# A change to a kernel

A Trainium2 kernel in raw Bass for eight cores. Each change is traced through the code before it is run; then its result is given, and at the end why.

## The inputs

From the reference program:

~~~python
kernel_name = 'mk_rec_standalone_d1_rec_r8_54cc5c'
~~~

The reference program's inputs, by name, type and shape, before any split over the cores:

~~~text
r_emb: float32 [2048, 320]
L0_rec_bn_weight: float32 [320]
L0_rec_bn_bias: float32 [320]
L0_rec_bn_mean: float32 [320]
L0_rec_bn_var: float32 [320]
L0_rec_se_w1: float32 [5, 40]
L0_rec_se_w2: float32 [40, 5]
L0_rec_w_bl: float32 [8, 8]
L0_rec_d_w1: float32 [1024, 12480]
L0_rec_d_b1: float32 [1024]
L0_rec_d_w2: float32 [512, 1024]
L0_rec_d_b2: float32 [512]
L0_rec_d_w3: float32 [1, 512]
L0_rec_d_b3: float32 [1]
~~~

## The kernel

This version passes the check below.

~~~python
import concourse.bass as bass
from concourse import mybir
CORES = 8
BATCH, FIELDS, EMB = 2048, 40, 8
ROWS = FIELDS * EMB
HID1, HID2, RED = 1024, 512, 5
BN_EPS = 1e-5
P = 128
HALF = P // 2
NB = BATCH // CORES
BTILES = NB // P
BANK = 512
HALVES = HID1 // BANK
GROUP = HALF // EMB
PHASES = 2
ROT = GROUP
KT2 = HID1 // P
PER_BANK = BANK // P
PARTS = 2
BLOCKS = [(0, 1), (2, 3), (4, 4), (1, 3), (3, 2)]
NATURAL = 3
LEFT = [(0, 1), (0, 2), (3, 2)]
LEFT_RUNS = [(1, 1, 0, 1), (0, 0, 0, 2), (1, 2, 1, 2), (0, 3, 2, 1)]
SPLIT_ROTATION = (0, 1)
CROSS = [(0, 1), (0, 2), (0, 4), (1, 3), (2, 2)]
def within_tiles():
    mine = [[("step", dl, ((ph, g), (ph, g + 1))) for dl in (1, 2, 3) for g in (0, 2)] + [("four", ph)]
            for ph in range(PHASES)]
    mixed = [("rest",)] + [("step", dl, ((0, 4), (1, 4))) for dl in (1, 2, 3)]
    return [mine[0], mixed + mine[1]]
def feature_tiles():
    tiles = []
    for ph, within in enumerate(within_tiles()):
        for c in range(ROT):
            tiles += [("cross", ph, c, j, blk) for j, blk in CROSS]
            share = -(-len(within) // (ROT - c)) if c or ph else 0
            tiles += within[:share]
            within = within[share:]
    return tiles
TILES = feature_tiles()
NT = len(TILES)
BN_COLS, WBL_COLS, MASK_COLS, SE1_COLS = 4 * len(BLOCKS), EMB, P, NATURAL * RED
HEAD = BN_COLS + WBL_COLS + MASK_COLS + SE1_COLS
WARM_UP = 10
FIRST, SECOND, THIRD, STACK = 0, 32, 64, 96
W_RAW = 6
W_RING = 4
P_RING = 4
LEFT_RING = 4
WITHIN_RING = 6
SPLIT = 3
W2_STEP = 76
W2_ROTATION = 6
BN_ORDER = [0, 1, 2, 4, 3]
SQUEEZE_AT, EXCITE_AT = 4, 8
def build():
    f32, f32r = mybir.dt.float32, mybir.dt.float32r
    ALU, ACT = mybir.AluOpType, mybir.ActivationFunctionType
    from contextlib import ExitStack
    nc = bass.Bass("TRN2", target_bir_lowering=False)
    def arg(name, shape):
        return nc.dram_tensor(name, shape, f32, kind="ExternalInput").ap()
    x_rows = arg("x_rows", (P, len(BLOCKS), NB))
    head_rows = arg("head_rows", (P, HEAD))
    identity = arg("identity", (P, P))
    se2_cols = arg("se2_cols", (RED, NATURAL * P))
    w1 = arg("w1", (NT, P, HID1))
    b1 = arg("b1", (1, HID1))
    w2 = arg("w2", (P, KT2, HID2))
    b2 = arg("b2", (1, HID2))
    w3 = arg("w3", (1, HID2))
    b3 = arg("b3", (1, 1))
    out = nc.dram_tensor("out", (BTILES, P, 1), f32, kind="ExternalOutput").ap()
    ctx = ExitStack()
    def sb(name, shape, dt=f32):
        return ctx.enter_context(nc.sbuf_tensor(name, shape, dt))
    def sem(name):
        return ctx.enter_context(nc.semaphore(name))
    wraw = sb("wraw", [P, W_RAW, HID1])
    whi = sb("whi", [P, W_RING, HID1], f32r)
    wlo = sb("wlo", [P, W_RING, HID1], f32r)
    praw = sb("praw", [P, P_RING, NB])
    phi = sb("phi", [P, P_RING, NB], f32r)
    plo = sb("plo", [P, P_RING, NB], f32r)
    v_tab = sb("v_tab", [P, PHASES, len(BLOCKS), NB])
    t_tab = sb("t_tab", [P, PHASES, NATURAL, NB])
    t_twice = sb("t_twice", [P, PHASES, 2, 2, NB])
    left = sb("left", [P, LEFT_RING, len(LEFT), NB])
    within = sb("within", [P, WITHIN_RING, 2, NB])
    w2raw = sb("w2raw", [P, KT2, HID2])
    w2hi = sb("w2hi", [P, KT2, HID2], f32r)
    w2lo = sb("w2lo", [P, KT2, HID2], f32r)
    h1 = sb("h1", [P, BTILES, HID1])
    h1hi = sb("h1hi", [P, BTILES, HALVES, BANK], f32r)
    h1lo = sb("h1lo", [P, BTILES, HALVES, BANK], f32r)
    b1s = sb("b1s", [P, HID1])
    b2s = sb("b2s", [P, HID2])
    w3s = sb("w3s", [P, HID2])
    b3s = sb("b3s", [P, 1])
    head = sb("head", [P, HEAD])
    bn = head[:, 0:BN_COLS].rearrange("p (k n) -> p k n", k=len(BLOCKS))
    wbl = head[:, BN_COLS:BN_COLS + WBL_COLS]
    mask = head[:, BN_COLS + WBL_COLS:HEAD - SE1_COLS]
    se1 = head[:, HEAD - SE1_COLS:HEAD].rearrange("p (k r) -> p k r", k=NATURAL)
    bn_work = sb("bn_work", [P, 6, len(BLOCKS)])
    diag = sb("diag", [P, P])
    idle = sb("idle", [P, BANK], mybir.dt.bfloat16)
    ident = sb("ident", [P, P])
    se2 = sb("se2", [RED, NATURAL * P])
    squeezed = sb("squeezed", [RED, NB])
    squeezed_parts = sb("squeezed_parts", [STACK, NB], f32r)
    se2_parts = sb("se2_parts", [STACK, NATURAL * P], f32r)
    y = sb("y", [P, BTILES, PARTS])
    y_bias = sb("y_bias", [P, BTILES])
    y_out = sb("y_out", [P, BTILES])
    warm = sb("warm", [1, 2])
    bank = ctx.enter_context(nc.psum_tensor("bank", [P, 8, BANK], f32))
    def h1_bank(bt, half):
        return bank[:, HALVES * bt + half, :]
    SMALL = HALVES * BTILES
    SQUEEZE = SMALL + NATURAL
    def turned_bank(half):
        return bank[:, SMALL + half, :]
    def h2_bank(bt, part):
        return h1_bank(0, 0) if bt and part else bank[:, SMALL + HALVES + bt, :]
    def h2_row(bt):
        return wraw[:, bt, 0:HID2]
    head_in, se_in, ident_in, tail_in, w2_in = (sem(n) for n in ("head_in", "se_in", "ident_in", "tail_in", "w2_in"))
    x_in = [sem(f"x_in{part}") for part in range(2)]
    warm_set, idle_set = sem("warm_set"), sem("idle_set")
    bn_step, bn_root, centred, scaled, diag_ready = (sem(n) for n in ("bn_step", "bn_root", "centred", "scaled", "diag_ready"))
    v_ready = [sem(f"v_ready{blk}") for blk in range(len(BLOCKS))]
    t_psum, t_ready = sem("t_psum"), sem("t_ready")
    squeeze_psum, squeeze_done, gate_psum, gated = (sem(n) for n in ("squeeze_psum", "squeeze_done", "gate_psum", "gated"))
    parts_cleared, squeeze_hi, squeeze_lo = sem("parts_cleared"), sem("squeeze_hi"), sem("squeeze_lo")
    right_in = sem("right_in")
    twice_in = [sem(f"twice_in{ph}") for ph in range(PHASES)]
    left_in = [sem(f"left_in{s}") for s in range(LEFT_RING)]
    within_in = [sem(f"within_in{s}") for s in range(WITHIN_RING)]
    w_in = [sem(f"w_in{s}") for s in range(W_RAW)]
    products, p_hi, p_lo = sem("products"), sem("p_hi"), sem("p_lo")
    w_hi, w_lo = sem("w_hi"), sem("w_lo")
    tile_done = sem("tile_done")
    w2_hi, w2_lo = sem("w2_hi"), sem("w2_lo")
    h1_psum, h1_ready, h1_turned, h1_hi, h1_lo = (sem(n) for n in ("h1_psum", "h1_ready", "h1_turned", "h1_hi", "h1_lo"))
    h2_psum, h2_biased, y_sum, y_biased, y_ready = (sem(n) for n in ("h2_psum", "h2_biased", "y_sum", "y_biased", "y_ready"))
    out_done = sem("out_done")
    crosses = {}
    withins = []
    for n, tile in enumerate(TILES):
        if tile[0] == "cross":
            crosses.setdefault((tile[1], tile[2]), []).append(n)
        else:
            withins.append(n)
    rotations = sorted(crosses)
    def left_dmas(ph, c):
        return 3 if c == 0 else 8 if (ph, c) == SPLIT_ROTATION else 4
    def within_dmas(tile):
        return 4 if tile[0] == "rest" else 8
    def left_slot(ph, c):
        return rotations.index((ph, c)) % LEFT_RING
    def left_count(ph, c):
        at = rotations.index((ph, c))
        return 16 * sum(left_dmas(*r) for r in rotations[at % LEFT_RING:at + 1:LEFT_RING])
    def within_slot(n):
        return withins.index(n) % WITHIN_RING
    def within_count(n):
        at = withins.index(n)
        return 16 * sum(within_dmas(TILES[m]) for m in withins[at % WITHIN_RING:at + 1:WITHIN_RING])
    def rows_of(n):
        return HALF if TILES[n][0] == "rest" else P
    def operands(n):
        tile, rows = TILES[n], rows_of(n)
        if tile[0] == "cross":
            _, ph, c, j, blk = tile
            if c == 0 and j == 0:
                t = t_tab[:, ph, 0, :] if n else bank[:, SMALL, 0:NB]
            else:
                t = left[:, left_slot(ph, c), j, :]
            return t, v_tab[:, ph, blk, :]
        return within[0:rows, within_slot(n), 0, :], within[0:rows, within_slot(n), 1, :]
    def group_rows(tab, ph, g, r0, rows):
        p0 = g % 2 * HALF + r0
        return tab[p0:p0 + rows, ph, g // 2, :]
    with ctx, nc.Block() as block:
        @block.sync
        def _(sp):
            def load_right():
                for blk in range(NATURAL, len(BLOCKS)):
                    for h, g in enumerate(BLOCKS[blk]):
                        sp.dma_start(v_tab[h * HALF:(h + 1) * HALF, 1, blk, :],
                                     group_rows(v_tab, 1, g, 0, HALF)).then_inc(right_in, 16)
            def load_twice(ph):
                for copy in range(2):
                    for odd in range(2):
                        sp.dma_start(t_twice[copy * HALF:(copy + 1) * HALF, ph, :, odd, :],
                                     t_tab[odd * HALF:(odd + 1) * HALF, ph, 0:2, :]).then_inc(twice_in[ph], 16)
            def load_left(ph, c):
                slot, signal = left_slot(ph, c), left_in[left_slot(ph, c)]
                at = rotations.index((ph, c))
                if at >= LEFT_RING:
                    sp.wait_ge(products, crosses[rotations[at - LEFT_RING]][-1] + 1)
                for h, g, j, n in LEFT_RUNS[1:] if c == 0 else LEFT_RUNS:
                    if c == 0:
                        runs = [(0, group_rows(t_tab, ph, g, 0, HALF))]
                        n, j = (1, 1) if (h, g) == (0, 0) else (n, j)
                    elif (ph, c) == SPLIT_ROTATION:
                        runs = [(0, group_rows(t_tab, ph, g, c * EMB, HALF - c * EMB)),
                                (HALF - c * EMB, group_rows(t_tab, ph, g, 0, c * EMB))]
                    else:
                        runs = [(0, t_twice[c * EMB:c * EMB + HALF, ph, g // 2, g % 2, :])]
                    for r0, src in runs:
                        rows = src.shape[0]
                        dst = left[h * HALF + r0:h * HALF + r0 + rows, slot, j:j + n, :]
                        sp.dma_start(dst, src.unsqueeze(1).to_broadcast([rows, n, NB])).then_inc(signal, 16)
            def load_within(n):
                slot, at, tile = within_slot(n), withins.index(n), TILES[n]
                signal = within_in[slot]
                if at >= WITHIN_RING:
                    sp.wait_ge(products, withins[at - WITHIN_RING] + 1)
                def move(side, p0, rows, ph, g, r0):
                    sp.dma_start(within[p0:p0 + rows, slot, side, :],
                                 group_rows((t_tab, v_tab)[side], ph, g, r0, rows)).then_inc(signal, 16)
                if tile[0] == "step":
                    straight = HALF - EMB * tile[1]
                    for h, (ph, g) in enumerate(tile[2]):
                        move(0, h * HALF, straight, ph, g, 0)
                        move(0, h * HALF + straight, HALF - straight, ph, g, 0)
                        move(1, h * HALF, straight, ph, g, HALF - straight)
                        move(1, h * HALF + straight, HALF - straight, ph, g, straight)
                else:
                    quarters = [(tile[1], g) for g in range(4)] if tile[0] == "four" else [(ph, 4) for ph in range(PHASES)]
                    for q, (ph, g) in enumerate(quarters):
                        move(0, q * HALF // 2, HALF // 2, ph, g, 0)
                        move(1, q * HALF // 2, HALF // 2, ph, g, HALF // 2)
            sp.dma_start(head[:], head_rows).then_inc(head_in, 16)
            sp.dma_start(v_tab[:, 0, 0:2, :], x_rows[:, 0:2, :]).then_inc(x_in[0], 16)
            sp.dma_start(v_tab[:, 0, 2:, :], x_rows[:, 2:, :]).then_inc(x_in[1], 16)
            sp.dma_start(se2[:], se2_cols).then_inc(se_in, 16)
            sp.wait_ge(t_ready, 2)
            load_left(0, 0)
            load_left(0, 1)
            load_twice(0)
            sp.wait_ge(twice_in[0], 64)
            sp.wait_ge(t_ready, NATURAL)
            sp.wait_ge(v_ready[0], 1)
            sp.wait_ge(v_ready[1], 1)
            sp.wait_ge(v_ready[2], 1)
            for n, tile in enumerate(TILES):
                if tile[0] != "cross":
                    load_within(n)
                elif crosses[tile[1], tile[2]][0] == n and (tile[1], tile[2]) > SPLIT_ROTATION:
                    _, ph, c, _, _ = tile
                    if (ph, c) == (1, 0):
                        sp.wait_ge(twice_in[1], 64)
                    load_left(ph, c)
                    at = rotations.index((ph, c))
                    if (ph, c) == (0, ROT - 2):
                        sp.wait_ge(gated, 2 * NATURAL)
                        load_right()
                        load_twice(1)
                    if (ph, c) == (1, 0):
                        sp.dma_start(ident[:], identity).then_inc(ident_in, 16)
                        sp.dma_start(b1s[:], b1.to_broadcast([P, HID1])).then_inc(tail_in, 16)
                        sp.dma_start(b2s[:], b2.to_broadcast([P, HID2])).then_inc(tail_in, 16)
                        sp.dma_start(w3s[:], w3.to_broadcast([P, HID2])).then_inc(tail_in, 16)
                        sp.dma_start(b3s[:], b3.to_broadcast([P, 1])).then_inc(tail_in, 16)
                    if W2_ROTATION <= at < W2_ROTATION + KT2:
                        k = at - W2_ROTATION
                        sp.dma_start(w2raw[:, k, :], w2[:, k, :]).then_inc(w2_in, 16)
            for bt in range(BTILES):
                sp.wait_ge(y_ready, bt + 1)
                sp.dma_start(out[bt], y_out[:, bt:bt + 1]).then_inc(out_done, 16)
            sp.wait_ge(out_done, 16 * BTILES)
        @block.gpsimd
        def _(pool):
            for n in range(NT):
                ahead = min(W_RAW, 3 + n // 4)
                if n >= ahead:
                    pool.wait_ge(w_lo, n - ahead + 1)
                pool.dma_start(wraw[:, n % W_RAW, :], w1[n]).then_inc(w_in[n % W_RAW], 16)
        @block.scalar
        def _(act):
            def round_w(n):
                act.wait_ge(w_in[n % W_RAW], 16 * (n // W_RAW + 1))
                if n >= W_RING:
                    act.wait_ge(tile_done, n - W_RING + 1)
                nc.scalar.activation(whi[:, n % W_RING, :], wraw[:, n % W_RAW, :], ACT.Copy).then_inc(w_hi, 1)
            def round_feature(n):
                act.wait_ge(products, n + 1)
                if n >= P_RING:
                    act.wait_ge(tile_done, n - P_RING + 1)
                rows = rows_of(n)
                nc.scalar.activation(phi[0:rows, n % P_RING, :], praw[0:rows, n % P_RING, :], ACT.Copy).then_inc(p_hi, 1)
            def copy_t(blk):
                act.wait_ge(t_psum, blk + 1)
                nc.scalar.activation(t_tab[:, 0, blk, :], bank[:, SMALL + blk, 0:NB], ACT.Copy).then_inc(t_ready, 1)
            def normalize(blk):
                act.wait_ge(centred, BN_ORDER.index(blk) + 1)
                act.wait_ge(scaled, 1)
                x = v_tab[:, 0, blk, :]
                nc.scalar.activation(x, x, ACT.Identity, scale=bn_work[:, 5, blk:blk + 1],
                                     bias=bn[:, blk, 1:2]).then_inc(v_ready[blk], 1)
            act.wait_ge(warm_set, 1)
            nc.scalar.activation(warm[:, 1:2], warm[:, 0:1], ACT.Sqrt)
            act.wait_ge(bn_step, 1)
            nc.scalar.activation(bn_work[:, 1, :], bn_work[:, 0, :], ACT.Sqrt).then_inc(bn_root, 1)
            round_w(0)
            normalize(2)
            act.wait_ge(products, 1)
            copy_t(0)
            copy_t(1)
            round_w(1)
            normalize(4)
            round_feature(1)
            copy_t(2)
            normalize(3)
            for n in range(2, NT):
                round_w(n)
                round_feature(n)
                if n == SQUEEZE_AT + 1:
                    act.wait_ge(parts_cleared, 2)
                    act.wait_ge(se_in, 16)
                    for at in (FIRST, SECOND):
                        nc.scalar.activation(se2_parts[at:at + RED, :], se2[:], ACT.Copy).then_inc(squeeze_hi, 1)
                    act.wait_ge(squeeze_done, 1)
                    for at in (FIRST, THIRD):
                        nc.scalar.activation(squeezed_parts[at:at + RED, :], squeezed[:], ACT.Copy).then_inc(squeeze_hi, 1)
                if n == W2_STEP - 1:
                    nc.scalar.activation(warm[:, 1:2], warm[:, 0:1], ACT.Sigmoid)
                if 0 <= n - W2_STEP < KT2:
                    k = n - W2_STEP
                    if k == 0:
                        act.wait_ge(w2_in, 16 * KT2)
                    nc.scalar.activation(w2hi[:, k, :], w2raw[:, k, :], ACT.Copy).then_inc(w2_hi, 1)
            for bt in range(BTILES):
                for half in range(HALVES):
                    act.wait_ge(h1_turned, HALVES * bt + half + 1)
                    nc.scalar.activation(h1hi[:, bt, half, :], turned_bank(half), ACT.Relu).then_inc(h1_hi, 1)
            for bt in range(BTILES):
                act.wait_ge(y_biased, bt + 1)
                act.wait_ge(y_sum, PARTS * (bt + 1))
                nc.scalar.activation(y_out[:, bt:bt + 1], y[:, bt, 1:2], ACT.Sigmoid, bias=y_bias[:, bt:bt + 1]).then_inc(y_ready, 1)
        @block.vector
        def _(dve):
            def product(n):
                tile, rows = TILES[n], rows_of(n)
                if tile[0] == "cross":
                    _, ph, c, j, blk = tile
                    if c == 0 and j == 0:
                        if n == 0:
                            dve.wait_ge(t_psum, 1)
                        elif ph == 0:
                            dve.wait_ge(t_ready, 1)
                    else:
                        dve.wait_ge(left_in[left_slot(ph, c)], left_count(ph, c))
                    if ph == 0:
                        dve.wait_ge(v_ready[blk], 1)
                    elif blk >= NATURAL:
                        dve.wait_ge(right_in, 64)
                else:
                    dve.wait_ge(within_in[within_slot(n)], within_count(n))
                if n >= P_RING:
                    dve.wait_ge(p_lo, n - P_RING + 1)
                a, b = operands(n)
                nc.vector.tensor_tensor(praw[0:rows, n % P_RING, :], a, b, ALU.mult).then_inc(products, 1)
            def split_w(n):
                dve.wait_ge(w_hi, n + 1)
                nc.vector.tensor_tensor(wlo[:, n % W_RING, :], wraw[:, n % W_RAW, :], whi[:, n % W_RING, :].bitcast(f32),
                                        ALU.subtract).then_inc(w_lo, 1)
            def split_feature(n):
                rows, slot = rows_of(n), n % P_RING
                dve.wait_ge(p_hi, n + 1)
                dst = phi[HALF:P, slot, :] if rows == HALF else plo[:, slot, :]
                nc.vector.tensor_tensor(dst, praw[0:rows, slot, :], phi[0:rows, slot, :].bitcast(f32),
                                        ALU.subtract).then_inc(p_lo, 1)
            def squeeze():
                dve.wait_ge(squeeze_psum, 1)
                nc.vector.tensor_scalar(squeezed[:], bank[0:RED, SQUEEZE, 0:NB], 1.0 / EMB, 0.0, ALU.mult, ALU.max)\
                    .then_inc(squeeze_done, 1)
            def split_squeeze():
                dve.wait_ge(squeeze_hi, 4)
                nc.vector.tensor_tensor(se2_parts[THIRD:THIRD + RED, :], se2[:], se2_parts[FIRST:FIRST + RED, :].bitcast(f32),
                                        ALU.subtract).then_inc(squeeze_lo, 1)
                nc.vector.tensor_tensor(squeezed_parts[SECOND:SECOND + RED, :], squeezed[:],
                                        squeezed_parts[FIRST:FIRST + RED, :].bitcast(f32), ALU.subtract).then_inc(squeeze_lo, 1)
            def gate(blk):
                dve.wait_ge(gate_psum, blk + 1)
                for tab in (v_tab, t_tab):
                    nc.vector.scalar_tensor_tensor(tab[:, 1, blk, :], bank[:, SMALL + blk, 0:NB], 0.0, tab[:, 0, blk, :],
                                                   ALU.max, ALU.mult).then_inc(gated, 1)
            var_eps, root, inv, sq, corr, scale = (bn_work[:, i, :] for i in range(6))
            nc.vector.memset(idle[:], 0.0).then_inc(idle_set, 1)
            nc.vector.memset(warm[:], 1.0).then_inc(warm_set, 1)
            nc.vector.memset(squeezed_parts[:].bitcast(f32), 0.0).then_inc(parts_cleared, 1)
            nc.vector.memset(se2_parts[:].bitcast(f32), 0.0).then_inc(parts_cleared, 1)
            def centre(blk):
                x = v_tab[:, 0, blk, :]
                nc.vector.tensor_scalar(x, x, bn[:, blk, 2:3], bn[:, blk, 0:1], ALU.subtract, ALU.mult).then_inc(centred, 1)
            def normalize(blk):
                x = v_tab[:, 0, blk, :]
                nc.vector.tensor_scalar(x, x, scale[:, blk:blk + 1], bn[:, blk, 1:2], ALU.mult, ALU.add).then_inc(v_ready[blk], 1)
            dve.wait_ge(head_in, 16)
            nc.vector.tensor_scalar(var_eps, bn[:, :, 3], BN_EPS, None, ALU.add).then_inc(bn_step, 1)
            nc.vector.tensor_tensor(diag[:].rearrange("p (i d) -> p i d", d=EMB),
                                    mask.rearrange("p (i d) -> p i d", d=EMB),
                                    wbl.unsqueeze(1).to_broadcast([P, P // EMB, EMB]), ALU.mult).then_inc(diag_ready, 1)
            dve.wait_ge(bn_root, 1)
            nc.vector.reciprocal(inv, root).then_inc(bn_step, 1)
            dve.wait_ge(bn_step, 2)
            nc.vector.tensor_tensor(sq, inv, var_eps, ALU.mult).then_inc(bn_step, 1)
            dve.wait_ge(x_in[0], 16)
            centre(0)
            dve.wait_ge(bn_step, 3)
            nc.vector.scalar_tensor_tensor(corr, sq, -0.5, inv, ALU.mult, ALU.mult).then_inc(bn_step, 1)
            centre(1)
            dve.wait_ge(bn_step, 4)
            nc.vector.scalar_tensor_tensor(scale, corr, 1.5, inv, ALU.add, ALU.mult).then_inc(scaled, 1)
            dve.wait_ge(scaled, 1)
            dve.wait_ge(centred, 2)
            normalize(0)
            normalize(1)
            dve.wait_ge(x_in[1], 16)
            centre(2)
            dve.wait_ge(v_ready[TILES[0][4]], 1)
            dve.wait_ge(t_psum, 1)
            nc.vector.tensor_tensor(phi[:, 0, :], *operands(0), ALU.mult).then_inc(p_hi, 1)
            product(0)
            centre(4)
            dve.wait_ge(products, 1)
            split_feature(0)
            split_w(0)
            product(1)
            for n in range(1, NT):
                if 1 < n < NT - 1:
                    product(n + 1)
                split_w(n)
                split_feature(n)
                if n == 1:
                    centre(3)
                    product(2)
                if n == SQUEEZE_AT:
                    squeeze()
                if n == SQUEEZE_AT + 2:
                    split_squeeze()
                if EXCITE_AT < n <= EXCITE_AT + NATURAL:
                    gate(n - EXCITE_AT - 1)
                if 0 <= n - W2_STEP < KT2:
                    k = n - W2_STEP
                    dve.wait_ge(w2_hi, k + 1)
                    nc.vector.tensor_tensor(w2lo[:, k, :], w2raw[:, k, :], w2hi[:, k, :].bitcast(f32),
                                            ALU.subtract).then_inc(w2_lo, 1)
            dve.wait_ge(tail_in, 64)
            for bt in range(BTILES):
                for half in range(HALVES):
                    cols = slice(half * BANK, (half + 1) * BANK)
                    dve.wait_ge(h1_psum, HALVES * bt + half + 1)
                    nc.vector.tensor_tensor(h1[:, bt, cols], h1_bank(bt, half), b1s[:, cols], ALU.add).then_inc(h1_ready, 1)
                for half in range(HALVES):
                    dve.wait_ge(h1_hi, HALVES * bt + half + 1)
                    nc.vector.scalar_tensor_tensor(h1lo[:, bt, half, :], turned_bank(half), 0.0,
                                                   h1hi[:, bt, half, :].bitcast(f32), ALU.max, ALU.subtract).then_inc(h1_lo, 1)
            for bt in range(BTILES):
                for part in range(PARTS):
                    cols = slice(part * HID2 // PARTS, (part + 1) * HID2 // PARTS)
                    row = h2_row(bt)[:, cols]
                    at = PARTS * bt + part
                    dve.wait_ge(h2_psum, at + 1)
                    nc.vector.tensor_tensor(row, h2_bank(bt, part)[:, cols], b2s[:, cols], ALU.add).then_inc(h2_biased, 1)
                    dve.wait_ge(h2_biased, at + 1)
                    nc.vector.scalar_tensor_tensor(row, row, 0.0, w3s[:, cols], ALU.max, ALU.mult,
                                                   accum_out=y[:, bt, part:part + 1]).then_inc(y_sum, 1)
                    if part == 0:
                        dve.wait_ge(y_sum, at + 1)
                        nc.vector.tensor_tensor(y_bias[:, bt:bt + 1], y[:, bt, 0:1], b3s[:], ALU.add).then_inc(y_biased, 1)
        @block.tensor
        def _(pe):
            def squeeze(blk):
                pe.wait_ge(v_ready[blk], 1)
                rows = HALF if blk == NATURAL - 1 else P
                return nc.tensor.matmul(bank[0:RED, SQUEEZE, 0:NB], se1[0:rows, blk, :], v_tab[0:rows, 0, blk, :],
                                        start=blk == 0, stop=blk == NATURAL - 1)
            def excite():
                pe.wait_ge(squeeze_lo, 2)
                pe.wait_ge(t_ready, NATURAL)
                for blk in range(NATURAL):
                    nc.tensor.matmul(bank[:, SMALL + blk, 0:NB], se2_parts[:, blk * P:(blk + 1) * P], squeezed_parts[:],
                                     start=True, stop=True).then_inc(gate_psum, 1)
            def layer1_first():
                cols = [slice(bt * P, (bt + 1) * P) for bt in range(BTILES)]
                def products(p_part, w_part, start):
                    for bt in range(BTILES):
                        for h in range(HALVES):
                            last = nc.tensor.matmul(h1_bank(bt, h), p_part[:, 0, cols[bt]], w_part[:, 0, h * BANK:(h + 1) * BANK],
                                                    start=start, stop=False)
                    return last
                products(phi, whi, True)
                pe.wait_ge(p_lo, 1)
                products(plo, whi, False)
                pe.wait_ge(w_lo, 1)
                return products(phi, wlo, False)
            def layer1(n, bt):
                slot, ws = n % P_RING, n % W_RING
                cols = slice(bt * P, (bt + 1) * P)
                whole, lo = phi[:, slot, cols], plo[:, slot, cols]
                final = n == NT - 1
                w = [[part[:, ws, h * BANK:(h + 1) * BANK] for h in range(HALVES)] for part in (whi, wlo)]
                if rows_of(n) == HALF:
                    for h in range(HALVES):
                        nc.tensor.matmul(h1_bank(bt, h), whole, w[0][h], start=False, stop=False)
                    for h in range(HALVES):
                        last = nc.tensor.matmul(h1_bank(bt, h), phi[0:HALF, slot, cols], wlo[0:HALF, ws, h * BANK:(h + 1) * BANK],
                                                start=False, stop=False)
                    return last
                if final:
                    for h in range(HALVES):
                        nc.tensor.matmul(h1_bank(bt, h), whole, w[0][h], start=False, stop=False)
                        nc.tensor.matmul(h1_bank(bt, h), whole, w[1][h], start=False, stop=False)
                        last = nc.tensor.matmul(h1_bank(bt, h), lo, w[0][h], start=False, stop=True)
                        last.then_inc(h1_psum, 1)
                    return None
                for h in range(HALVES):
                    nc.tensor.matmul(h1_bank(bt, h), whole, w[0][h], start=False, stop=False)
                pe.wait_ge(w_lo, n + 1)
                for h in range(HALVES):
                    nc.tensor.matmul(h1_bank(bt, h), whole, w[1][h], start=False, stop=False)
                pe.wait_ge(p_lo, n + 1)
                for h in range(HALVES):
                    last = nc.tensor.matmul(h1_bank(bt, h), lo, w[0][h], start=False, stop=False)
                return last
            def tile_ready(n):
                pe.wait_ge(w_hi, n + 1)
                pe.wait_ge(p_hi, n + 1)
                if rows_of(n) == HALF or n == NT - 1:
                    pe.wait_ge(w_lo, n + 1)
                    pe.wait_ge(p_lo, n + 1)
            def turn(bt):
                pe.wait_ge(ident_in, 16)
                for half in range(HALVES):
                    pe.wait_ge(h1_ready, HALVES * bt + half + 1)
                    if bt:
                        pe.wait_ge(h1_lo, HALVES * (bt - 1) + half + 1)
                    for q in range(PER_BANK):
                        k = half * PER_BANK + q
                        last = nc.tensor.transpose(turned_bank(half)[:, q * P:(q + 1) * P], h1[:, bt, k * P:(k + 1) * P], ident[:])
                    last.then_inc(h1_turned, 1)
            def layer2(bt, half, part, cols):
                pe.wait_ge(h1_lo, HALVES * bt + half + 1)
                for q in range(PER_BANK):
                    k = half * PER_BANK + q
                    hi, lo = (part[:, bt, half, q * P:(q + 1) * P] for part in (h1hi, h1lo))
                    dst = h2_bank(bt, part)[:, cols]
                    nc.tensor.matmul(dst, hi, w2hi[:, k, cols], start=k == 0, stop=False)
                    nc.tensor.matmul(dst, hi, w2lo[:, k, cols], start=False, stop=False)
                    last = nc.tensor.matmul(dst, lo, w2hi[:, k, cols], start=False, stop=k == KT2 - 1)
                return last
            def project(blk):
                pe.wait_ge(v_ready[blk], 1)
                nc.tensor.matmul(bank[:, SMALL + blk, 0:NB], diag[:], v_tab[:, 0, blk, :], start=True, stop=True).then_inc(t_psum, 1)
            pe.wait_ge(idle_set, 1)
            for _ in range(WARM_UP):
                nc.tensor.matmul(bank[:, SQUEEZE, :], idle[:, 0:P], idle[:], start=True, stop=True)
            pe.wait_ge(diag_ready, 1)
            project(0)
            project(1)
            squeeze(0)
            squeeze(1)
            for n in range(NT - SPLIT):
                tile_ready(n)
                if n:
                    layer1(n, 0)
                    layer1(n, 1).then_inc(tile_done, 1)
                else:
                    layer1_first().then_inc(tile_done, 1)
                    project(2)
                    squeeze(2).then_inc(squeeze_psum, 1)
                if n == EXCITE_AT:
                    excite()
            for n in range(NT - SPLIT, NT):
                tile_ready(n)
                layer1(n, 0)
            pe.wait_ge(w2_lo, KT2)
            pe.wait_ge(gated, 2 * NATURAL)
            for n in range(NT - SPLIT, NT):
                if n == NT - 1:
                    turn(0)
                layer1(n, 1)
            whole = slice(0, HID2)
            layer2(0, 0, 0, whole)
            turn(1)
            layer2(0, 1, 0, whole).then_inc(h2_psum, PARTS)
            for part in range(PARTS):
                cols = slice(part * HID2 // PARTS, (part + 1) * HID2 // PARTS)
                for half in range(HALVES):
                    last = layer2(1, half, part, cols)
                last.then_inc(h2_psum, 1)
    return nc
def feature_columns():
    import itertools
    import numpy as np
    pair = {p: n for n, p in enumerate(itertools.combinations(range(FIELDS), 2))}
    def columns(phase, i, j):
        first = ((0 if phase else len(pair)) + pair[i, j]) * EMB
        return list(range(first, first + EMB))
    order = []
    for tile in TILES:
        rows = []
        if tile[0] == "cross":
            _, phase, c, j, blk = tile
            for h in range(2):
                for r in range(GROUP):
                    rows += columns(phase, GROUP * LEFT[j][h] + (r + c) % GROUP, GROUP * BLOCKS[blk][h] + r)
        elif tile[0] == "step":
            delta = tile[1]
            for phase, g in tile[2]:
                for r in range(GROUP - delta):
                    rows += columns(phase, GROUP * g + r, GROUP * g + r + delta)
                for r in range(delta):
                    rows += columns(phase, GROUP * g + r, GROUP * g + r + GROUP - delta)
        else:
            for phase, g in ([(tile[1], g) for g in range(4)] if tile[0] == "four" else [(ph, 4) for ph in range(PHASES)]):
                for r in range(GROUP // 2):
                    rows += columns(phase, GROUP * g + r, GROUP * g + r + GROUP // 2)
            if tile[0] == "rest":
                rows = rows + rows
        order.append(rows)
    return np.array(order)
def kernel(**inputs):
    import numpy as np
    from concourse.bass_utils import run_bass_kernel_spmd
    def get(name):
        return np.asarray(inputs["L0_rec_" + name])
    def by_block(a):
        groups = a.reshape(-1, HALF, a.shape[1])
        return groups[np.array(BLOCKS)].reshape(len(BLOCKS), P, -1).transpose(1, 0, 2)
    bn = np.stack([get("bn_weight"), get("bn_bias"), get("bn_mean"), get("bn_var")], axis=1)
    field_of = np.arange(P) // EMB
    shared = {
        "head_rows": np.concatenate([by_block(bn).reshape(P, BN_COLS),
                                     np.tile(get("w_bl").T, (P // EMB, 1)),
                                     (field_of[:, None] == field_of[None, :]).astype(np.float32),
                                     by_block(np.repeat(get("se_w1").T, EMB, axis=0))[:, 0:NATURAL].reshape(P, SE1_COLS)], axis=1),
        "identity": np.eye(P, dtype=np.float32),
        "se2_cols": by_block(np.repeat(get("se_w2"), EMB, axis=0))[:, 0:NATURAL].transpose(2, 1, 0).reshape(RED, NATURAL * P),
        "w1": get("d_w1").T[feature_columns()],
        "b1": get("d_b1").reshape(1, HID1),
        "w2": get("d_w2").T.reshape(KT2, P, HID2).transpose(1, 0, 2),
        "b2": get("d_b2").reshape(1, HID2),
        "w3": get("d_w3").reshape(1, HID2),
        "b3": get("d_b3").reshape(1, 1),
    }
    shared = {n: np.ascontiguousarray(a) for n, a in shared.items()}
    xT = np.asarray(inputs["r_emb"]).T
    in_maps = [dict(shared, x_rows=np.ascontiguousarray(by_block(xT[:, c * NB:(c + 1) * NB]))) for c in range(CORES)]
    ran = run_bass_kernel_spmd(build(), in_maps, core_ids=list(range(CORES)))
    return np.concatenate([ran.results[c]["out"].reshape(NB, 1) for c in range(CORES)])
~~~

## The check

Each version is built for the chip and then run in the instruction-level simulator with its race detector on. The run must end, and the outputs must be finite and agree with the reference within bounds. A version can fail by a data race, a semaphore race, a deadlock, NaN or inf, wrong values, a read of memory that it has not written, or a refusal by the build. The simulator fills memory that was never written with NaN and refuses most reads of bytes that still belong to an earlier tile.

## Change 1, to the kernel above

~~~diff
--- before.py
+++ after.py
@@ -19,10 +19,12 @@
 PARTS = 2
 BLOCKS = [(0, 1), (2, 3), (4, 4), (1, 3), (3, 2)]
 NATURAL = 3
-LEFT = [(0, 1), (0, 2), (3, 2)]
+LEFT = [(0, 1), (0, 2), (3, 2), (2, 3)]
+SHIFTED = 3
 LEFT_RUNS = [(1, 1, 0, 1), (0, 0, 0, 2), (1, 2, 1, 2), (0, 3, 2, 1)]
 SPLIT_ROTATION = (0, 1)
 CROSS = [(0, 1), (0, 2), (0, 4), (1, 3), (2, 2)]
+CROSS_IN_PLACE = [(0, 1), (0, 2), (0, 4), (1, 3), (3, 2)]
 def within_tiles():
     mine = [[("step", dl, ((ph, g), (ph, g + 1))) for dl in (1, 2, 3) for g in (0, 2)] + [("four", ph)]
             for ph in range(PHASES)]
@@ -32,7 +34,7 @@
     tiles = []
     for ph, within in enumerate(within_tiles()):
         for c in range(ROT):
-            tiles += [("cross", ph, c, j, blk) for j, blk in CROSS]
+            tiles += [("cross", ph, c, j, blk) for j, blk in (CROSS if c else CROSS_IN_PLACE)]
             share = -(-len(within) // (ROT - c)) if c or ph else 0
             tiles += within[:share]
             within = within[share:]
@@ -52,6 +54,7 @@
 W2_STEP = 76
 W2_ROTATION = 6
 BN_ORDER = [0, 1, 2, 4, 3]
+T_ORDER = [1, 0, 2]
 SQUEEZE_AT, EXCITE_AT = 4, 8
 def build():
     f32, f32r = mybir.dt.float32, mybir.dt.float32r
@@ -85,7 +88,7 @@
     v_tab = sb("v_tab", [P, PHASES, len(BLOCKS), NB])
     t_tab = sb("t_tab", [P, PHASES, NATURAL, NB])
     t_twice = sb("t_twice", [P, PHASES, 2, 2, NB])
-    left = sb("left", [P, LEFT_RING, len(LEFT), NB])
+    left = sb("left", [P, LEFT_RING, SHIFTED, NB])
     within = sb("within", [P, WITHIN_RING, 2, NB])
     w2raw = sb("w2raw", [P, KT2, HID2])
     w2hi = sb("w2hi", [P, KT2, HID2], f32r)
@@ -153,15 +156,16 @@
         else:
             withins.append(n)
     rotations = sorted(crosses)
+    shifted = [r for r in rotations if r[1]]
     def left_dmas(ph, c):
-        return 3 if c == 0 else 8 if (ph, c) == SPLIT_ROTATION else 4
+        return 8 if (ph, c) == SPLIT_ROTATION else 4
     def within_dmas(tile):
         return 4 if tile[0] == "rest" else 8
     def left_slot(ph, c):
-        return rotations.index((ph, c)) % LEFT_RING
+        return shifted.index((ph, c)) % LEFT_RING
     def left_count(ph, c):
-        at = rotations.index((ph, c))
-        return 16 * sum(left_dmas(*r) for r in rotations[at % LEFT_RING:at + 1:LEFT_RING])
+        at = shifted.index((ph, c))
+        return 16 * sum(left_dmas(*r) for r in shifted[at % LEFT_RING:at + 1:LEFT_RING])
     def within_slot(n):
         return withins.index(n) % WITHIN_RING
     def within_count(n):
@@ -173,8 +177,10 @@
         tile, rows = TILES[n], rows_of(n)
         if tile[0] == "cross":
             _, ph, c, j, blk = tile
-            if c == 0 and j == 0:
-                t = t_tab[:, ph, 0, :] if n else bank[:, SMALL, 0:NB]
+            if n == 0:
+                t = bank[:, SMALL, 0:NB]
+            elif c == 0:
+                t = t_tab[:, ph, 0 if j == 0 else 1, :]
             else:
                 t = left[:, left_slot(ph, c), j, :]
             return t, v_tab[:, ph, blk, :]
@@ -197,14 +203,12 @@
                                      t_tab[odd * HALF:(odd + 1) * HALF, ph, 0:2, :]).then_inc(twice_in[ph], 16)
             def load_left(ph, c):
                 slot, signal = left_slot(ph, c), left_in[left_slot(ph, c)]
-                at = rotations.index((ph, c))
+                at = shifted.index((ph, c))
                 if at >= LEFT_RING:
-                    sp.wait_ge(products, crosses[rotations[at - LEFT_RING]][-1] + 1)
-                for h, g, j, n in LEFT_RUNS[1:] if c == 0 else LEFT_RUNS:
-                    if c == 0:
-                        runs = [(0, group_rows(t_tab, ph, g, 0, HALF))]
-                        n, j = (1, 1) if (h, g) == (0, 0) else (n, j)
-                    elif (ph, c) == SPLIT_ROTATION:
+                    sp.wait_ge(products, crosses[shifted[at - LEFT_RING]][-1] + 1)
+                for h, g, j, n in sorted(LEFT_RUNS, key=lambda run: run[1] < 2):
+                    if (ph, c) == SPLIT_ROTATION:
+                        sp.wait_ge(t_ready, T_ORDER.index(g // 2) + 1)
                         runs = [(0, group_rows(t_tab, ph, g, c * EMB, HALF - c * EMB)),
                                 (HALF - c * EMB, group_rows(t_tab, ph, g, 0, c * EMB))]
                     else:
@@ -234,26 +238,27 @@
                         move(0, q * HALF // 2, HALF // 2, ph, g, 0)
                         move(1, q * HALF // 2, HALF // 2, ph, g, HALF // 2)
             sp.dma_start(head[:], head_rows).then_inc(head_in, 16)
-            sp.dma_start(v_tab[:, 0, 0:2, :], x_rows[:, 0:2, :]).then_inc(x_in[0], 16)
             sp.dma_start(v_tab[:, 0, 2:, :], x_rows[:, 2:, :]).then_inc(x_in[1], 16)
             sp.dma_start(se2[:], se2_cols).then_inc(se_in, 16)
-            sp.wait_ge(t_ready, 2)
-            load_left(0, 0)
             load_left(0, 1)
             load_twice(0)
-            sp.wait_ge(twice_in[0], 64)
             sp.wait_ge(t_ready, NATURAL)
             sp.wait_ge(v_ready[0], 1)
             sp.wait_ge(v_ready[1], 1)
             sp.wait_ge(v_ready[2], 1)
+            load_within(withins[0])
+            sp.wait_ge(twice_in[0], 64)
+            load_left(0, 2)
             for n, tile in enumerate(TILES):
                 if tile[0] != "cross":
-                    load_within(n)
-                elif crosses[tile[1], tile[2]][0] == n and (tile[1], tile[2]) > SPLIT_ROTATION:
+                    if n != withins[0]:
+                        load_within(n)
+                elif crosses[tile[1], tile[2]][0] == n:
                     _, ph, c, _, _ = tile
-                    if (ph, c) == (1, 0):
+                    if (ph, c) == (1, 1):
                         sp.wait_ge(twice_in[1], 64)
-                    load_left(ph, c)
+                    if c and (ph, c) > (0, 2):
+                        load_left(ph, c)
                     at = rotations.index((ph, c))
                     if (ph, c) == (0, ROT - 2):
                         sp.wait_ge(gated, 2 * NATURAL)
@@ -276,6 +281,8 @@
         def _(pool):
             for n in range(NT):
                 ahead = min(W_RAW, 3 + n // 4)
+                if 1 <= n <= 2:
+                    pool.wait_ge(x_in[n - 1], 16)
                 if n >= ahead:
                     pool.wait_ge(w_lo, n - ahead + 1)
                 pool.dma_start(wraw[:, n % W_RAW, :], w1[n]).then_inc(w_in[n % W_RAW], 16)
@@ -301,15 +308,16 @@
                 x = v_tab[:, 0, blk, :]
                 nc.scalar.activation(x, x, ACT.Identity, scale=bn_work[:, 5, blk:blk + 1],
                                      bias=bn[:, blk, 1:2]).then_inc(v_ready[blk], 1)
+            act.dma_start(v_tab[:, 0, 0:2, :], x_rows[:, 0:2, :]).then_inc(x_in[0], 16)
             act.wait_ge(warm_set, 1)
             nc.scalar.activation(warm[:, 1:2], warm[:, 0:1], ACT.Sqrt)
             act.wait_ge(bn_step, 1)
             nc.scalar.activation(bn_work[:, 1, :], bn_work[:, 0, :], ACT.Sqrt).then_inc(bn_root, 1)
             round_w(0)
+            copy_t(1)
             normalize(2)
             act.wait_ge(products, 1)
             copy_t(0)
-            copy_t(1)
             round_w(1)
             normalize(4)
             round_feature(1)
@@ -347,11 +355,11 @@
                 tile, rows = TILES[n], rows_of(n)
                 if tile[0] == "cross":
                     _, ph, c, j, blk = tile
-                    if c == 0 and j == 0:
-                        if n == 0:
-                            dve.wait_ge(t_psum, 1)
-                        elif ph == 0:
-                            dve.wait_ge(t_ready, 1)
+                    if n == 0:
+                        dve.wait_ge(t_psum, 1)
+                    elif c == 0:
+                        if ph == 0:
+                            dve.wait_ge(t_ready, 2)
                     else:
                         dve.wait_ge(left_in[left_slot(ph, c)], left_count(ph, c))
                     if ph == 0:
@@ -362,6 +370,14 @@
                     dve.wait_ge(within_in[within_slot(n)], within_count(n))
                 if n >= P_RING:
                     dve.wait_ge(p_lo, n - P_RING + 1)
+                if tile[0] == "cross" and tile[2] == 0 and tile[3] == 1:
+                    if ph == 0:
+                        dve.wait_ge(v_ready[len(BLOCKS) - 1], 1)
+                    for h in range(2):
+                        last = nc.vector.tensor_tensor(praw[h * HALF:(h + 1) * HALF, n % P_RING, :], t_tab[0:HALF, ph, h, :],
+                                                       v_tab[0:HALF, ph, NATURAL + h, :], ALU.mult)
+                    last.then_inc(products, 1)
+                    return
                 a, b = operands(n)
                 nc.vector.tensor_tensor(praw[0:rows, n % P_RING, :], a, b, ALU.mult).then_inc(products, 1)
             def split_w(n):
@@ -409,36 +425,33 @@
             nc.vector.reciprocal(inv, root).then_inc(bn_step, 1)
             dve.wait_ge(bn_step, 2)
             nc.vector.tensor_tensor(sq, inv, var_eps, ALU.mult).then_inc(bn_step, 1)
-            dve.wait_ge(x_in[0], 16)
-            centre(0)
             dve.wait_ge(bn_step, 3)
             nc.vector.scalar_tensor_tensor(corr, sq, -0.5, inv, ALU.mult, ALU.mult).then_inc(bn_step, 1)
-            centre(1)
             dve.wait_ge(bn_step, 4)
             nc.vector.scalar_tensor_tensor(scale, corr, 1.5, inv, ALU.add, ALU.mult).then_inc(scaled, 1)
-            dve.wait_ge(scaled, 1)
-            dve.wait_ge(centred, 2)
-            normalize(0)
-            normalize(1)
-            dve.wait_ge(x_in[1], 16)
-            centre(2)
+            dve.wait_ge(x_in[0], 16)
+            for blk in range(2):
+                centre(blk)
+                dve.wait_ge(scaled, 1)
+                dve.wait_ge(centred, blk + 1)
+                normalize(blk)
             dve.wait_ge(v_ready[TILES[0][4]], 1)
             dve.wait_ge(t_psum, 1)
             nc.vector.tensor_tensor(phi[:, 0, :], *operands(0), ALU.mult).then_inc(p_hi, 1)
             product(0)
-            centre(4)
             dve.wait_ge(products, 1)
             split_feature(0)
+            dve.wait_ge(x_in[1], 16)
+            centre(2)
             split_w(0)
+            centre(4)
             product(1)
+            centre(3)
             for n in range(1, NT):
-                if 1 < n < NT - 1:
-                    product(n + 1)
                 split_w(n)
                 split_feature(n)
-                if n == 1:
-                    centre(3)
-                    product(2)
+                if n < NT - 1:
+                    product(n + 1)
                 if n == SQUEEZE_AT:
                     squeeze()
                 if n == SQUEEZE_AT + 2:
@@ -563,8 +576,6 @@
             pe.wait_ge(diag_ready, 1)
             project(0)
             project(1)
-            squeeze(0)
-            squeeze(1)
             for n in range(NT - SPLIT):
                 tile_ready(n)
                 if n:
@@ -573,6 +584,8 @@
                 else:
                     layer1_first().then_inc(tile_done, 1)
                     project(2)
+                    squeeze(0)
+                    squeeze(1)
                     squeeze(2).then_inc(squeeze_psum, 1)
                 if n == EXCITE_AT:
                     excite()
~~~

### Trace

**Step 1. Hunks in order.**
- `LEFT` gains `(2, 3)`, `SHIFTED = 3`, `CROSS_IN_PLACE` is new, and `feature_tiles` uses it at c = 0.
- `T_ORDER` is new; `left` keeps three columns through `SHIFTED`.
- `shifted` replaces `rotations` for the left ring: `left_slot`, `left_count`, `load_left`.
- `operands` reads `t_tab` directly at c = 0.
- `load_left` drops c = 0, sorts its runs and waits on `t_ready` per run.
- SP start: blocks 0 and 1 of x leave this queue; waits and early loads are reordered.
- Pool: waits on `x_in` before weights 1 and 2.
- ACT: issues the x DMA, and `copy_t(1)` moves forward.
- `product`: new waits and a two-instruction form for c = 0, j = 1.
- DVE: batch-norm order, `centre` places, and `product(n + 1)` after the splits.
- PE: `squeeze(0)` and `squeeze(1)` move behind `project(2)`.

**Step 2. Do the new c = 0 tiles compute what the weight rows expect?** `feature_columns` uses `LEFT[j]` and `BLOCKS[blk]`.
- Tile 1 is (j 0, blk 2): groups 0, 1 against 4, 4. Operands are `t_tab[:, 0, 0]` and `v_tab[:, 0, 2]`. They match.
- Tile 3 is (1, 3): LEFT (0, 2), BLOCKS (1, 3). In the special form, h = 0 takes `t_tab[0:64, ph, 0]` (group 0) and `v_tab[0:64, ph, 3]` (group 1). h = 1 takes `t_tab[0:64, ph, 1]` (group 2) and `v_tab[0:64, ph, 4]`, which is group 3 because BLOCKS[4] = (3, 2). The pairs are 0-1 and 2-3, as ordered.
- Tile 4 is (3, 2): LEFT (2, 3) against (4, 4). `operands` picks `t_tab` column 1, which holds groups 2 and 3.

The same pair set is covered as by the old (3, 2) with (4, 4); only the halves swap, and the host order follows. Values agree.

**Step 3. Is the two-instruction product legal and fully signalled?** Both inputs of each instruction start at partition 0, so the two-quadrant hazard of the Trainium skill's VectorE page does not arise. The h = 1 output starts at partition 64. Only `last.then_inc(products, 1)` signals. Could ACT's `round_feature(3)` read rows 0–63 too early? VectorE is a strict FIFO, and by that page's held rule the second instruction, whose output starts in another quadrant than the first's, starts only after every earlier Vector instruction finished. The increment therefore covers both halves. Exactly one increment per tile remains, so `products` still counts n + 1.

Reads: phase 0 waits `t_ready` 2, `v_ready[3]` and `v_ready[4]`. Phase 1 has blk = 3, so `dve.wait_ge(right_in, 64)` covers all four loads into blocks 3 and 4. Phase 1 `t_tab` is written by `gate` on this engine at n = 9 to 11; tile 50 comes dozens of DVE–ACT handshakes later (`split_feature` waits on `p_hi`, which follows a later `products`). The praw slot is guarded by `p_lo` at n − 3.

**Step 4. `t_ready` order.** ACT now runs `copy_t(1)`, `copy_t(0)`, `copy_t(2)`, giving 1, 2, 3. `T_ORDER.index(1) + 1` = 1 and `T_ORDER.index(0) + 1` = 2. `load_left(0, 1)` sorts g = 2, 3 first (wait 1), then g = 1, 0 (wait 2). `load_twice(0)` follows and reads both blocks after value 2. `excite` needs 3. Only ACT increments it, so no other increment can meet a wait.

`copy_t(1)` reads bank 5 while DVE reads bank 4 and PE writes banks 0–3, or later 6 and 7. No bank is shared. `copy_t(0)` still waits `products` 1, after both DVE reads of bank 4.

**Step 5. Left ring.** `shifted` has 14 entries. (0,1) is slot 0 with 4 runs × 2 pieces = 8 DMAs, count 128. (0,2) is slot 1, count 64. (0,5) is index 4, slot 0, count 128 + 64 = 192; its load waits products of (0,1)'s last tile, 9 + 1 = 10. (1,1) is index 7, slot 3, waiting on (0,4). The last, (1,7), is index 13, slot 1, guarded by (1,3). The SP loop loads only `c and (ph, c) > (0, 2)`, and (0,1), (0,2) are loaded earlier, so each is loaded once. j never exceeds 2 for c > 0, inside `SHIFTED`.

(0,2) reads `t_twice` after `twice_in[0]` 64; (1,1) waits `twice_in[1]` 64, and all later phase 1 rotations follow it.

**Step 6. Within loads.** `withins[0]` is tile 10. It is loaded once, after `t_ready` 3 and `v_ready` 0–2; the loop skips it. Tile 16 and later load in place. Phase 1 withins come after `sp.wait_ge(gated, 6)` at (0,6). The removed `twice_in[1]` wait at (1,0) guarded nothing that (1,0) still reads.

**Step 7. Does the start deadlock?**
- ACT issues x blocks 0 and 1, then the roots. DVE computes bn through `scaled`; each of `sq`, `corr`, `scale` has its `bn_step` wait.
- DVE then waits `x_in[0]`, centres and normalises 0 with `centred` 1, then 1 with `centred` 2. PE projects both: `t_psum` 2.
- ACT passes `round_w(0)` and `copy_t(1)`, then `normalize(2)` waits `centred` 3. DVE reaches `centre(2)` after `product(0)`, `split_feature(0)` and `x_in[1]`; none needs the stalled ACT.
- ACT then does `copy_t(0)`, `round_w(1)`, and `normalize(4)` with `centred` 4. `centre(4)` precedes `product(1)`, whose wait is `t_ready` 2. That closes.
- `round_feature(1)` needs products 2. `copy_t(2)` needs `t_psum` 3: PE `project(2)` follows `layer1_first`, which needs `p_lo` 1 and `w_lo` 1, both already done. `normalize(3)` needs `centred` 5, `centre(3)` after `product(1)`.
- Pool needs only `x_in` and `w_lo`; weight 3 waits `w_lo` 1.

The `BN_ORDER` counts 3, 4, 5 for blocks 2, 4, 3 match the new order.

**Step 8. DVE loop.** n = 1 gives `split_w(1)`, `split_feature(1)`, `product(2)`. n = 9 gives `product(10)`, waiting `within_in[0]` 128, already requested. The last product is at n = NT − 2. Each tile is produced once. Products now follow the split of the preceding tile, so `p_lo` waits are already met. ACT's next rounding waits on products, while DVE's splits of tile n wait on roundings of n only; no cycle appears. `gate(0)` at n = 9 needs `excite` after tile 8, whose inputs are split by then.

**Step 9. PE squeeze.** Bank 7: `squeeze(0)` has `start=True`, then 1 and 2 accumulate consecutively; `project(2)` wrote bank 6, so no other group cuts in. `squeeze_psum` comes with blk 2, before DVE's n = 4 read. The v_tab blocks are final by their `v_ready`.

**Step 10. W2 wait.** ACT at n = 76 needs eight w2 loads; SP issues the eighth at (1,5), tile 80. Reaching it needs only older products: `load_left(1,5)` waits on (1,1)'s last, tile 58, and the within load at tile 79 waits on tile 53. No stall.

**Step 11. Weighing.** No fault was found. The riskiest new access is the split product into praw with one increment; `last.then_inc(products, 1)` behind the in-order queue and held second instruction closes it, with `right_in` 64 and the `v_ready` waits ordering its inputs. The forecast is a pass, with residual doubt about how the race detector treats the unsignalled first half.

Verdict before the run: it passes the check (chance of passing: 85 in 100).

### Result

The version passed the check. It also gave the right result on a Trainium2 chip.

## Why change 1 passed

A near version failed with a data race:

~~~text
PsumBankConflict: PSUM bank conflict (core 0): DVE READ(bank) and the earlier Activation READ(bank) both use PSUM bank 4, partitions 0-31, and nothing orders them: the earlier instruction is Activation instruction #5 and engine DVE is only synchronized with Activation instructions through #3.
Prior Instruction I-519 : ACT Activation out=[dt.float32@t_tab_set:[[1536, 128], [1, 256]]] in=[dt.float32@bank_set+2048:[[4096, 128], [1, 256]], 0, 1, 0] func=ActivationFunctionType.Copy  update:S[t_ready]++1
[cut]
~~~

From that version to this one:

~~~diff
--- before.py
+++ after.py
@@ -55,4 +55,5 @@
 W2_ROTATION = 6
 BN_ORDER = [0, 1, 2, 4, 3]
+T_ORDER = [1, 0, 2]
 SQUEEZE_AT, EXCITE_AT = 4, 8
 def build():
@@ -206,7 +207,7 @@
                 if at >= LEFT_RING:
                     sp.wait_ge(products, crosses[shifted[at - LEFT_RING]][-1] + 1)
-                for h, g, j, n in LEFT_RUNS:
+                for h, g, j, n in sorted(LEFT_RUNS, key=lambda run: run[1] < 2):
                     if (ph, c) == SPLIT_ROTATION:
-                        sp.wait_ge(t_ready, g // 2 + 1)
+                        sp.wait_ge(t_ready, T_ORDER.index(g // 2) + 1)
                         runs = [(0, group_rows(t_tab, ph, g, c * EMB, HALF - c * EMB)),
                                 (HALF - c * EMB, group_rows(t_tab, ph, g, 0, c * EMB))]
@@ -314,7 +315,8 @@
             nc.scalar.activation(bn_work[:, 1, :], bn_work[:, 0, :], ACT.Sqrt).then_inc(bn_root, 1)
             round_w(0)
-            copy_t(0)
             copy_t(1)
             normalize(2)
+            act.wait_ge(products, 1)
+            copy_t(0)
             round_w(1)
             normalize(4)
@@ -358,5 +360,5 @@
                     elif c == 0:
                         if ph == 0:
-                            dve.wait_ge(t_ready, 1 if j == 0 else 2)
+                            dve.wait_ge(t_ready, 2)
                     else:
                         dve.wait_ge(left_in[left_slot(ph, c)], left_count(ph, c))
~~~

The easiest place to break is bank 4 at the start. `project(0)` puts t block 0 there. DVE reads it twice, for `phi[:, 0, :]` and in `product(0)`, and ACT reads it once, in `copy_t(0)`. In this version `act.wait_ge(products, 1)` stands before `copy_t(0)`. Only `product(0)` can make `products` 1, and it is the later DVE read on an in-order queue, so ACT's read comes after both.

The near version had `copy_t(0)` straight after `round_w(0)`, with no such wait. Its message fits: the ACT source at offset 2048 is bank 4 (4 × 512), the destination is `t_tab` block 0, and the update is `t_ready`. The DVE partner is the first product or `product(0)`, the only bank 4 reads that DVE makes before `split_w(0)` waits for a later ACT instruction than the `bn_root` one; the printed part of the message does not name which.

Moving `copy_t(1)` (bank 5) ahead keeps ACT busy without touching bank 4. `t_ready` then counts block 1 first, hence `T_ORDER = [1, 0, 2]`, the sorted runs, and `dve.wait_ge(t_ready, 2)` for every later c = 0 product in phase 0.

The rule comes from the message and the Trainium skill's PSUM page: two engines on one bank and quadrant at the same time collide, reads against reads included. The near version on a chip: not run.

The trace in hindsight. Step 4 decided it: `copy_t(0)` waits for `products` 1, "after both DVE reads of bank 4", and `t_ready` counts block 1, then 0, then 2. The recount agrees: 14 shifted rotations, 192 for (0,5), tile 50 for the split product in phase 1, tile 80 for the eighth w2 load, with waits on tiles 58 and 53. Step 11 ranked the split product as riskiest; the near version's failure was at the bank 4 reads, which step 4 had already closed. The pass settles the doubt in step 11 about the unsignalled first half for the race detector, and the chip run gave the right result.

To carry over. When a copy out of PSUM is moved earlier on one engine, check that waits still order it, before or after, against every read of the same bank and quadrant by another engine, and renumber each wait that counted the copies in their old order.
